# A change to a kernel

A Trainium2 kernel in Tile for eight cores. Each change is traced through the code before it is run; then its result is given, and at the end why.

## The kernel

This version passes the check below.

~~~python
from contextlib import ExitStack
import ml_dtypes
import numpy as np
from concourse import mybir
from concourse.libnrt import PhysicalAddress, get_dma_mask_from_physical, logical_to_physical_core_id
BF = mybir.dt.bfloat16
FH = mybir.dt.float16
F32 = mybir.dt.float32
ALU = mybir.AluOpType
AF = mybir.ActivationFunctionType
ET = mybir.EngineType
P = 128
H = 16
HD = 8
ISC = float(1.0 / np.sqrt(8.0))
RT = float(np.sqrt(128.0))
def input_shard_spec():
    s = (("core_a", "core_b", "hbm"), None, None)
    return {"x": s, "ctx_1024": s}
def _tables():
    p = np.arange(P)
    mask4 = ((p[:, None] % 32) // 8 == np.arange(4)[None, :]).astype(np.float32)
    blk = ((p[:, None] // 8) == np.arange(H)[None, :]).astype(np.float32)
    sel = np.zeros((P, 8, P), np.float32)
    for a in range(8):
        for q in range(P):
            sel[2 * a + q // 64, a, q] = 1.0
    pos = 2 * (p % 64) + p // 64
    dec = 0.5 * np.exp(-0.1 * np.abs(pos[:, None] - pos[None, :]).astype(np.float32))
    bf = ml_dtypes.bfloat16
    return np.concatenate([mask4, blk], axis=1).astype(bf), sel.reshape(P, 1024).astype(bf), dec.astype(np.float32)
def _eps_cols():
    e = 128e-5
    a = np.float16(np.sqrt(e))
    if float(a) ** 2 > e:
        a = np.nextafter(a, np.float16(0))
    b = np.float16(np.sqrt(e - float(a) ** 2))
    return float(a), float(b)
def kernel(tc, ins, outs):
    nc = tc.nc
    out = outs[0]
    V, S, G, T = nc.vector, nc.scalar, nc.gpsimd, nc.tensor
    tb_np, sel_np, dec_np = _tables()
    tb_d = nc.inline_tensor(tb_np, name="c_tb")
    sel_d = nc.inline_tensor(sel_np, name="c_sel")
    dec_d = nc.inline_tensor(dec_np, name="c_dec")
    with (
        tc.sbuf_pool(name="const", bufs=1) as cp,
        tc.sbuf_pool(name="work", bufs=1) as wp,
        tc.sbuf_pool(name="exps", bufs=8) as ep,
        tc.psum_pool(name="sc", bufs=4) as scp,
        tc.psum_pool(name="mm", bufs=4) as mp,
        tc.manual_schedule(),
        ExitStack() as stack,
    ):
        def row(ap):
            return ap.rearrange("(o p) -> o p", o=1)
        def col(ap):
            return ap.rearrange("(p o) -> p o", o=1)
        A = lambda k: ins["L0_attn_" + k]
        X = lambda k: ins["L0_xattn_" + k]
        def load(eng, name, shape, src, dt=BF):
            t = cp.tile(shape, dt, name=name)
            eng.dma_start(out=t[:], in_=src)
            return t
        S.preload_act_table_set("silu_and_others")
        br = cp.tile([P, 672], BF, name="br")
        V.memset(br[:], 0.0)
        ones = cp.tile([P, 256], BF, name="ones")
        V.memset(ones[:], 1.0)
        qb = br[:, 0:512].rearrange("p (i q) -> p i q", i=4)
        apb = br[:, 512:544]
        xvrow = br[:, 544:672]
        sp, gp = nc.sync, nc.gpsimd
        x_sb = load(sp, "x_sb", [P, 2, P], ins["x"][:, :, :].rearrange("b t d -> t b d"))
        ident = cp.tile([P, P], BF, name="ident")
        G.memset(ident[:], 1.0)
        G.affine_select(out=ident[:], in_=ident[:], pattern=[[-1, P]], compare_op=ALU.is_equal, fill=0.0, base=0, channel_multiplier=1)
        Wek = load(sp, "Wek", [P, P], A("Wek")[:, :])
        Weq = load(sp, "Weq", [P, P], A("Weq")[:, :])
        gp.dma_start(out=qb[0:1, 1, :], in_=row(A("bek")[:]))
        gp.dma_start(out=qb[0:1, 0, :], in_=row(A("beq")[:]))
        tb = load(gp, "tb", [P, 20], tb_d[:, :])
        gp.dma_start(out=qb[0:1, 2, :], in_=row(A("bq")[:]))
        Wk = load(sp, "Wk", [P, P], A("Wk")[:, :])
        Wq = load(sp, "Wq", [P, P], A("Wq")[:, :])
        apw = cp.tile([32, P], BF, name="apw")
        sp.dma_start(out=apw[0:16, :], in_=A("amp_w")[:, :])
        sp.dma_start(out=apw[16:32, :], in_=A("ph_w")[:, :])
        gp.dma_start(out=apb[0:1, 0:16], in_=row(A("amp_b")[:]))
        gp.dma_start(out=apb[0:1, 16:32], in_=row(A("ph_b")[:]))
        dec = load(sp, "dec", [P, P], dec_d[:, :], F32)
        mixn = load(sp, "mixn", [P, HD], A("mix_w").rearrange("h o d -> (h o) d"))
        Wv = load(sp, "Wv", [P, P], A("Wv")[:, :])
        bvc = load(gp, "bvc", [P, 1], col(A("bv")[:]))
        mbc = load(gp, "mbc", [P, 1], A("mix_b")[:, :].rearrange("h (d o) -> (h d) o", o=1))
        bd = cp.tile([P, H, HD], BF, name="bd")
        G.tensor_tensor(bd[:], mixn[:].unsqueeze(1).to_broadcast([P, H, HD]), tb[:, 4:20].unsqueeze(2).to_broadcast([P, H, HD]), ALU.mult)
        boc = load(gp, "boc", [P, 1], col(A("bo")[:]))
        Wo = load(sp, "Wo", [P, P], A("Wo")[:, :])
        c_sb = load(sp, "c_sb", [P, 2, P], ins["ctx_1024"][:, :, :].rearrange("b t d -> t b d"))
        xWk = load(sp, "xWk", [P, P], X("Wk")[:, :])
        xWv = load(sp, "xWv", [P, P], X("Wv")[:, :])
        lnb = load(sp, "lnb", [P, P], row(A("ln_b")[:]).to_broadcast([P, P]))
        lng = load(sp, "lng", [P, P], row(A("ln_g")[:]).to_broadcast([P, P]))
        xWq = load(sp, "xWq", [P, P], X("Wq")[:, :])
        xWo = load(sp, "xWo", [P, P], X("Wo")[:, :])
        gw = load(sp, "gw", [16, P], ins["L0_ffn_gate_w"][:, :])
        w2 = load(sp, "w2", [P, 8, P], ins["L0_ffn_w2"][:, :, :].rearrange("(a e) i o -> (e i) a o", e=2))
        sel = load(sp, "sel", [P, 8, P], sel_d[:, :].rearrange("e (a q) -> e a q", a=8))
        w1 = load(sp, "w1", [P, 16, 64], ins["L0_ffn_w1"][:, :, :].rearrange("e h i -> h e i"))
        w3 = load(sp, "w3", [P, 16, 64], ins["L0_ffn_w3"][:, :, :].rearrange("e h i -> h e i"))
        pid = cp.tile([P, P], BF, name="pid")
        V.tensor_copy(pid[:].rearrange("p (s t) -> p s t", s=2), ident[:].rearrange("p (t s) -> p s t", s=2))
        nhz = cp.tile([P, 2], F32, name="nhz")
        V.memset(nhz[:, 0:1], -0.5)
        V.memset(nhz[:, 1:2], 0.0)
        nhalf = nhz[:, 0:1]
        vaug = wp.tile([P, 2, H, 9], FH, name="vaug")
        V.memset(vaug[:, :, :, 8:9], 1.0)
        v2aug = wp.tile([P, 2, H, 9], FH, name="v2aug")
        V.memset(v2aug[:, :, :, 8:9], 1.0)
        ea, eb = _eps_cols()
        epsc = cp.tile([P, 2], FH, name="epsc")
        V.memset(epsc[:], 0.0)
        V.memset(epsc[0:1, 0:1], ea)
        V.memset(epsc[0:1, 1:2], eb)
        em = [wp.tile([P, P], BF, name=f"em{b}") for b in range(2)]
        for b in range(2):
            V.memset(em[b][:], 0.0)
        every = wp.tile([64, 2, 8, 256], BF, name="every")
        V.memset(every[:, 0], 0.0)
        S.copy(every[:, 1].rearrange("p r f -> p (r f)").bitcast(F32), nhz[0:64, 1:2].to_broadcast([64, 1024]))
        def tps(srcs, name="ps_t", dt=BF, idn=None):
            ps = mp.tile([P, len(srcs), P], dt, name=name, tag="mm")
            for i, s in enumerate(srcs):
                T.transpose(ps[:, i, : s.shape[0]], s, ident[: s.shape[0], : s.shape[0]])
            return ps
        def flat(t):
            return t.rearrange("p a b -> p (a b)")
        identh = cp.tile([P, P], FH, name="identh")
        V.tensor_copy(identh[:], ident[:])
        cen = cp.tile([P, P], BF, name="cen")
        V.tensor_scalar(cen[:], ident[:], -1.0 / P, None, ALU.add)
        cenh = cp.tile([P, P], FH, name="cenh")
        V.tensor_scalar(cenh[:], ident[:], -1.0 / P, None, ALU.add)
        xT = cp.tile([P, 2, P], BF, name="xT")
        xTf = flat(xT[:])
        psx = mp.tile([P, 2, P], F32, name="psx", tag="mm")
        for b in range(2):
            T.matmul(psx[:, b, :], lhsT=x_sb[:, b, :], rhs=pid[:], start=True, stop=True)
        V.tensor_copy(xT[:], psx[:])
        wA = cp.tile([P, 2, P], BF, name="wA")
        ps = tps([Wek[:], Weq[:]])
        S.copy(wA[:], ps[:])
        maskrep = cp.tile([P, 4, P], FH, name="maskrep")
        V.tensor_copy(maskrep[:], tb[:, 0:4].unsqueeze(2).to_broadcast([P, 4, P]))
        pek = scp.tile([P, 256], F32, name="pek", tag="sc")
        peq = scp.tile([P, 256], F32, name="peq", tag="sc")
        for i, t in ((1, pek), (0, peq)):
            T.matmul(t[:], lhsT=qb[:, i, :], rhs=ones[:], start=True, stop=False, skip_group_check=True)
        for i, t in ((0, pek), (1, peq)):
            T.matmul(t[:], lhsT=wA[:, i, :], rhs=xTf, start=False, stop=True, skip_group_check=True)
        ekT = wp.tile([P, 256], FH, name="ekT")
        eqT = wp.tile([P, 256], FH, name="eqT")
        qT = wp.tile([P, 256], FH, name="qT")
        kT = wp.tile([P, 256], FH, name="kT")
        eqm = [wp.tile([P, 4, P], FH, name=f"eqm{b}") for b in range(2)]
        qm = [wp.tile([P, 4, P], FH, name=f"qm{b}") for b in range(2)]
        q2m = [wp.tile([P, 4, P], FH, name=f"q2m{b}") for b in range(2)]
        def masked(eng, dst, src):
            eng.tensor_tensor(dst[:], src.unsqueeze(1).to_broadcast([P, 4, P]), maskrep[:], ALU.mult)
        masked(V, eqm[0], peq[:, 0:P])
        S.copy(ekT[:], pek[:])
        wA2 = cp.tile([P, 2, P], BF, name="wA2")
        ps = tps([Wk[:], Wq[:]])
        S.copy(wA2[:], ps[:])
        ps = tps([apw[:]])
        apT = cp.tile([P, 32], BF, name="apT")
        S.copy(apT[:], ps[:, 0, 0:32])
        S.copy(eqT[:, P:256], peq[:, P:256])
        pq_ = mp.tile([P, 2, 256], F32, name="pq_", tag="mm")
        idc = cp.tile([P, 2, H, HD], BF, name="idc")
        idf = idc[:].rearrange("p a h d -> p (a h d)")
        i8 = ident[:].rearrange("p (h d) -> p h d", d=8)
        rv = cp.tile([P, 384], BF, name="rv")
        sct = {}
        ctxt = {}
        def hslice(j):
            return slice(32 * j, 32 * j + 32)
        def E(b, j):
            sc = scp.tile([P, 4, P], F32, name="sc", tag="sc")
            sct[b, j] = sc
            T.matmul(sc[:], lhsT=ekT[hslice(j), b * P : b * P + P], rhs=eqm[b][hslice(j)], start=True, stop=False, skip_group_check=True)
        def M(b, j):
            sc = sct[b, j]
            V.tensor_tensor(sc[:], sc[:], dec[:].unsqueeze(1).to_broadcast([P, 4, P]), ALU.mult)
        exs = {}
        def SM(b, j):
            sc = sct[b, j]
            T.matmul(sc[:], lhsT=kT[hslice(j), b * P : b * P + P], rhs=qm[b][hslice(j)], start=False, stop=True, skip_group_check=True)
        def EX(b, j):
            ex = ep.tile([P, 4, P], BF, name="ex")
            exs[b, j] = ex
            S.activation(ex[:], sct[b, j][:], AF.Exp, scale=ISC)
        def AVn(b):
            ctxt[b] = mp.tile([P, H, 9], F32, name="ctx", tag="mm")
        def AV(b, j, va):
            for h in range(4):
                T.matmul(ctxt[b][:, 4 * j + h, :], lhsT=exs[b, j][:, h, :], rhs=va[:, b, 4 * j + h, :], start=True, stop=True)
        def CS(b):
            for j in range(4):
                sc = scp.tile([P, 4, P], F32, name="sc", tag="sc")
                T.matmul(sc[:], lhsT=k2T[hslice(j), b * P : b * P + P], rhs=q2m[b][hslice(j)], start=True, stop=True, skip_group_check=True)
                sct[b, j] = sc
        def CX(b, j):
            ex = ep.tile([P, 4, P], BF, name="ex")
            exs[b, j] = ex
            S.activation(ex[:], sct[b, j][:], AF.Exp, scale=ISC)
        rall = wp.tile([P, 4, H], F32, name="rall")
        t12 = wp.tile([P, 2, 2, H, HD], F32, name="t12")
        D = {}
        def n1(b, slot, name):
            ctx = ctxt[b]
            r = rall[:, slot, :]
            V.reciprocal(r, ctx[:, :, 8:9].rearrange("p h o -> p (h o)"))
            cn = wp.tile([P, H, HD], FH, name="cn_" + name)
            V.tensor_tensor(cn[:], ctx[:, :, 0:8], r.unsqueeze(2).to_broadcast([P, H, HD]), ALU.mult)
            D["cn", name] = cn
        def nT(name):
            pt = mp.tile([P, P], FH, name="pt", tag="mm")
            T.transpose(pt[:], D["cn", name][:].rearrange("p h d -> p (h d)"), identh[:])
            D["pt", name] = pt
        def n2(name, eng=None):
            ct = wp.tile([P, P], FH, name="ct_" + name)
            (S.copy if eng is S else V.tensor_copy)(ct[:], D["pt", name][:])
            D["ct", name] = ct
        def opre(name, res_l, res_r, bc):
            po = mp.tile([P, 130], F32, name="po", tag="mm")
            T.matmul(po[:, 128:130], lhsT=ones[:, 0:P], rhs=epsc[:], start=True, stop=True, skip_group_check=True)
            T.matmul(po[:, 0:P], lhsT=res_l, rhs=res_r, start=True, stop=False, skip_group_check=True)
            T.matmul(po[:, 0:P], lhsT=bc[:].to_broadcast([P, P]), rhs=cen[:], start=False, stop=False, skip_group_check=True)
            D["po", name] = po
        def opr(name, wo):
            T.matmul(D["po", name][:, 0:P], lhsT=D["ct", name][:], rhs=wo, start=False, stop=True, skip_group_check=True)
        def rstd(name):
            po = D["po", name]
            junk = wp.tile([P, 130], BF, name="jk_" + name)
            ss = wp.tile([P, 1], F32, name="ss_" + name)
            S.activation(junk[:], po[:], AF.Square, accum_out=ss[:])
            rs = wp.tile([P, 1], F32, name="rs_" + name)
            G.tensor_tensor(rs[:], ss[:], nhalf, ALU.pow)
            D["rs", name] = rs
        x1T = wp.tile([P, 2, P], FH, name="x1T")
        x2T = wp.tile([P, 2, P], FH, name="x2T")
        res = wp.tile([P, 2, P], BF, name="res")
        def z1(b):
            z = wp.tile([P, P], F32, name=f"z{b}")
            V.tensor_tensor(z[:], D["po", f"s{b}"][:, 0:P], lngs[:], ALU.mult)
            D["z", b] = z
        def z2(b):
            z = D["z", b]
            V.scalar_tensor_tensor(z[:], z[:], D["rs", f"s{b}"][:], xb[:, b, :], ALU.mult, ALU.add)
        def z3(b):
            st = wp.tile([P, 6], F32, name=f"st{b}")
            V.bn_stats(st[:], D["z", b][:])
            D["st", b] = st
        def z4(b):
            mv = wp.tile([P, 2], F32, name=f"mv{b}")
            V.bn_aggr(mv[:], D["st", b][:])
            D["mv", b] = mv
        def z5(b):
            ve = wp.tile([P, 1], F32, name=f"ve{b}")
            V.tensor_scalar(ve[:], D["mv", b][:, 1:2], 1e-5, None, ALU.add)
            r2 = wp.tile([P, 1], F32, name=f"r2{b}")
            G.tensor_tensor(r2[:], ve[:], nhalf, ALU.pow)
            D["r2", b] = r2
        def x1n(b):
            x1 = wp.tile([P, P], FH, name=f"x1{b}")
            V.tensor_scalar(x1[:], D["z", b][:], D["mv", b][:, 0:1], D["r2", b][:], ALU.subtract, ALU.mult)
            pt = mp.tile([P, P], FH, name="pt", tag="mm")
            T.transpose(pt[:], x1[:], identh[:])
            D["pt", f"x1{b}"] = pt
        def x1t(b):
            V.tensor_copy(x1T[:, b, :], D["pt", f"x1{b}"][:])
            pq2 = mp.tile([P, P], F32, name="pq2", tag="mm")
            T.matmul(pq2[:], lhsT=qb[:, 3, :], rhs=ones[:, 0:P], start=True, stop=False)
            T.matmul(pq2[:], lhsT=xWqT[:], rhs=x1T[:, b, :], start=False, stop=True)
            D["pq2", b] = pq2
        def q2(b):
            masked(V, q2m[b], D["pq2", b][:])
        def x2n(b):
            x2 = wp.tile([P, P], FH, name=f"x2{b}")
            V.tensor_scalar(x2[:], D["po", f"c{b}"][:, 0:P], D["rs", f"c{b}"][:], RT, ALU.mult, ALU.mult)
            pt = mp.tile([P, P], FH, name="pt", tag="mm")
            T.transpose(pt[:], x2[:], identh[:])
            D["pt", f"x2{b}"] = pt
        def x2t(b):
            V.tensor_copy(x2T[:, b, :], D["pt", f"x2{b}"][:])
        def g1(b):
            pl = mp.tile([P, 16], F32, name="pl", tag="mm")
            T.matmul(pl[:], lhsT=x2T[:, b, :], rhs=gwT[:], start=True, stop=True)
            m8 = wp.tile([P, 8], F32, name=f"m8{b}")
            V.max(m8[:], pl[:])
            t = wp.tile([P, 16], F32, name=f"t{b}")
            S.activation(t[:], pl[:], AF.Tanh, scale=-1.0, bias=m8[:, 0:1])
            D["g", b] = (pl, m8, t)
        def g2(b):
            pl, m8, t = D["g", b]
            dn = wp.tile([P, 16], F32, name=f"dn{b}")
            V.tensor_scalar(dn[:], t[:], 1.0, None, ALU.add)
            V.reciprocal(dn[:], dn[:])
            V.scalar_tensor_tensor(dn[:], t[:], 1.0, dn[:], ALU.subtract, ALU.mult)
            ev = wp.tile([P, 16], F32, name=f"ev{b}")
            sm = wp.tile([P, 1], F32, name=f"sm{b}")
            V.scalar_tensor_tensor(ev[:], pl[:], m8[:, 3:4], dn[:], ALU.is_ge, ALU.mult, accum_out=sm[:])
            V.reciprocal(sm[:], sm[:])
            V.tensor_scalar(em[b][:, 0:16], ev[:], sm[:], None, ALU.mult)
        def g3(b):
            pt = mp.tile([P, P], BF, name="pt", tag="mm")
            T.transpose(pt[:], em[b][:], ident[:])
            scT = wp.tile([P, P], BF, name=f"scT{b}")
            V.tensor_copy(scT[:], pt[:])
            D["scT", b] = scT
        def gu(b, c):
            for n, w in (("g", w1), ("u", w3)):
                t = scp.tile([P, 4, P], F32, name=n, tag="sc")
                D[n, b, c] = t
                for k in range(4):
                    a = 4 * c + k
                    T.matmul(t[:, k, :], lhsT=w[:, 2 * a : 2 * a + 2, :].rearrange("p e i -> p (e i)"), rhs=x2T[:, b, :], start=True, stop=True)
        def silu(b, c):
            sg = wp.tile([P, 4, P], BF, name=f"sg{b}{c}")
            S.activation(sg[:], D["g", b, c][:], AF.Silu)
            D["sg", b, c] = sg
        def uev(b, c):
            ue = wp.tile([P, 4, P], BF, name=f"ue{b}{c}")
            S.copy(ue[:], D["u", b, c][:])
            D["ue", b, c] = ue
        def mulu(b, c):
            sg = D["sg", b, c]
            u = D["ue", b, c] if ("ue", b, c) in D else D["u", b, c]
            V.tensor_tensor(sg[:], sg[:], u[:], ALU.mult)
        def pbm(b, c):
            pb = mp.tile([P, 4, P], F32, name="pb", tag="mm")
            for k in range(4):
                T.matmul(pb[:, k, :], lhsT=sel[:, 4 * c + k, :], rhs=D["scT", b][:], start=True, stop=True)
            D["pb", b, c] = pb
        def actm(b, c):
            act = wp.tile([P, 4, P], BF, name=f"act{b}{c}")
            V.tensor_tensor(act[:], D["sg", b, c][:], D["pb", b, c][:], ALU.mult)
            D["act", b, c] = act
        def fpre(b):
            po = mp.tile([P, 130], F32, name="po", tag="mm")
            T.matmul(po[:, 128:130], lhsT=ones[:, 0:P], rhs=epsc[:], start=True, stop=True, skip_group_check=True)
            T.matmul(po[:, 0:P], lhsT=x2T[:, b, :], rhs=cenh[:], start=True, stop=False, skip_group_check=True)
            D["po", f"f{b}"] = po
        def w2m(b, c):
            po = D["po", f"f{b}"]
            for k in range(4):
                T.matmul(po[:, 0:P], lhsT=D["act", b, c][:, k, :], rhs=w2c[:, 4 * c + k, :], start=False, stop=c == 1 and k == 3, skip_group_check=True)
        def fin(b):
            V.tensor_scalar(res[:, b, :], D["po", f"f{b}"][:, 0:P], D["rs", f"f{b}"][:], RT, ALU.mult, ALU.mult)
        def send(b):
            recv = cc.sems[b]
            for arm in tc.SwitchCoreId([ET.Pool], n=128):
                rank = arm.logical % 8
                base = arm.logical - rank
                phys = [logical_to_physical_core_id(base + r, arm.node_id_4, trn_type="TRN2") for r in range(8)]
                masks = [get_dma_mask_from_physical(p, phys[0]) for p in phys]
                pa = PhysicalAddress.from_phys(phys[0])
                for i in range(2):
                    cc.remote_dma(every[:, b, rank, i * P : i * P + P], res[64 * i : 64 * i + 64, b, :], remote_sem=recv,
                                  pid=pa.pnc, routing_id=pa.rid, dma_engine_mask=masks[rank])
                if rank == 0:
                    cc.wait_inc(recv, 2 * sum(bin(m).count("1") for m in masks), acquire=[every[:]])
            ov = out[:, :, :].rearrange("(r b) (p s) d -> b p r (s d)", b=2, s=2)
            st = (nc.scalar if b else nc.sync).dma_start(out=ov[b], in_=every[:, b])
            if b == 1:
                tc.declare_no_dep(st.ins, D["store"], reason="the two stores write disjoint rows of out")
            D["store"] = st.ins
        cc = stack.enter_context(tc.collective(replica_groups=[list(range(8))], shared_outs=[every[:]], sems=2))
        T.matmul(pq_[:, 1, :], lhsT=wA2[:, 0, :], rhs=xTf, start=True, stop=True, skip_group_check=True)
        T.matmul(pq_[:, 0, :], lhsT=wA2[:, 1, :], rhs=xTf, start=True, stop=False, skip_group_check=True)
        T.matmul(pq_[:, 0, :], lhsT=qb[:, 2, :], rhs=ones[:], start=False, stop=True, skip_group_check=True)
        pap = mp.tile([P, 2, 2, 16], F32, name="pap", tag="mm")
        E(0, 0)
        for b in range(2):
            o = pap[:, b].rearrange("p a h -> p (a h)")
            T.matmul(o, lhsT=xT[:, b, :], rhs=apT[:], start=True, stop=False, skip_group_check=True)
            T.matmul(o, lhsT=ones[:, 0:P], rhs=apb, start=False, stop=True, skip_group_check=True)
        for j in range(1, 4):
            E(0, j)
        S.copy(kT[:], pq_[:, 1, :])
        ta = wp.tile([P, 2, 16], F32, name="ta")
        th = wp.tile([P, 2, 16], F32, name="th")
        s1 = wp.tile([P, 2, 16], F32, name="s1")
        s2 = wp.tile([P, 2, 16], F32, name="s2")
        S.copy(qT[:], pq_[:, 0, :])
        S.activation(th[:], pap[:, :, 1, :], AF.Tanh)
        S.activation(ta[:], pap[:, :, 0, :], AF.Tanh, scale=0.5)
        S.activation(s1[:], th[:], AF.Sin, scale=3.1415925)
        S.activation(s2[:], th[:], AF.Sin, scale=3.1415925 / 2)
        S.preload_act_table_set("exp_and_others")
        V.tensor_copy(idf[:, 0:P], ident[:])
        V.tensor_copy(idc[:, 1, :, 1:8], i8[:, :, 0:7])
        V.tensor_copy(idc[:, 1, :, 0:1], i8[:, :, 7:8])
        V.tensor_copy(rv[:, 0:P], ident[:])
        M(0, 0)
        masked(G, eqm[1], eqT[:, P:256])
        gp.dma_start(out=qb[0:1, 3, :], in_=row(X("bq")[:]))
        gp.dma_start(out=xvrow[0:1, :], in_=row(X("bv")[:]))
        xboc = load(gp, "xboc", [P, 1], col(X("bo")[:]))
        psm = mp.tile([P, 256], F32, name="psm", tag="mm")
        T.matmul(psm[:], lhsT=bd[:].rearrange("p h d -> p (h d)"), rhs=idf, start=True, stop=True)
        masked(V, qm[0], qT[:, 0:P])
        SM(0, 0)
        M(0, 1)
        EX(0, 0)
        S.copy(rv[:, P:384], psm[:])
        M(0, 2)
        SM(0, 1)
        EX(0, 1)
        M(0, 3)
        SM(0, 2)
        psv = mp.tile([P, 384], F32, name="psv", tag="mm")
        T.matmul(psv[:], lhsT=Wv[:], rhs=rv[:], start=True, stop=True)
        E(1, 0)
        masked(V, qm[1], qT[:, P:256])
        wV = cp.tile([P, 384], FH, name="wV")
        S.copy(wV[:], psv[:])
        EX(0, 2)
        c12 = wp.tile([P, 2, 2, 16], F32, name="c12")
        aa = wp.tile([P, 2, 16], F32, name="aa")
        G.tensor_scalar(aa[:], ta[:], 1.0, 0.15, ALU.add, ALU.mult)
        G.tensor_tensor(s2[:], s2[:], s2[:], ALU.mult)
        G.tensor_scalar(s2[:], s2[:], -2.0, 1.0, ALU.mult, ALU.add)
        G.tensor_tensor(c12[:, :, 0, :], s2[:], aa[:], ALU.mult)
        G.tensor_tensor(c12[:, :, 1, :], s1[:], aa[:], ALU.mult)
        SM(0, 3)
        EX(0, 3)
        pvs = [mp.tile([P, 384], F32, name="pv", tag="mm") for _ in range(2)]
        def pvpre(b):
            pv = pvs[b]
            T.matmul(pv[:], lhsT=bvc[:].to_broadcast([P, P]), rhs=rv[:], start=True, stop=False, skip_group_check=True)
            T.matmul(pv[:, 128:384], lhsT=mbc[:].to_broadcast([P, P]), rhs=idf, start=False, stop=False, skip_group_check=True)
        def pvm(b):
            T.matmul(pvs[b][:], lhsT=xT[:, b, :], rhs=wV[:], start=False, stop=True, skip_group_check=True)
        def vmix1(b):
            V.tensor_tensor(t12[:, b], pvs[b][:, 128:384].rearrange("p (a h d) -> p (a h) d", a=2, d=8),
                            c12[:, b].rearrange("p a h -> p (a h)").unsqueeze(2).to_broadcast([P, 32, 8]), ALU.mult)
            G.tensor_tensor(t12[:, b, 0], t12[:, b, 0], t12[:, b, 1], ALU.add)
        def vmix3(b):
            V.tensor_tensor(vaug[:, b, :, 0:8], pvs[b][:, 0:128].rearrange("p (h d) -> p h d", d=8), t12[:, b, 0], ALU.add)
        pvpre(0)
        pvm(0)
        M(1, 0)
        E(1, 1)
        vmix1(0)
        SM(1, 0)
        EX(1, 0)
        M(1, 1)
        vmix3(0)
        E(1, 2)
        SM(1, 1)
        EX(1, 1)
        M(1, 2)
        E(1, 3)
        AVn(0)
        for j in range(4):
            AV(0, j, vaug)
        SM(1, 2)
        EX(1, 2)
        pvpre(1)
        pvm(1)
        M(1, 3)
        n1(0, 0, "s0")
        vmix1(1)
        SM(1, 3)
        EX(1, 3)
        wOc = cp.tile([P, P], FH, name="wOc")
        psw = mp.tile([P, P], F32, name="psw", tag="mm")
        T.matmul(psw[:], lhsT=Wo[:], rhs=cen[:], start=True, stop=True)
        nT("s0")
        S.copy(wOc[:], psw[:])
        n2("s0")
        vmix3(1)
        opre("s0", xT[:, 0, :], cen[:], boc)
        opr("s0", wOc[:])
        rstd("s0")
        lngs = cp.tile([P, P], F32, name="lngs")
        G.tensor_scalar(lngs[:], lng[:], RT, None, ALU.mult)
        psb = mp.tile([P, 2, P], F32, name="psb", tag="mm")
        T.matmul(psb[:], lhsT=pid[:], rhs=x_sb[:], start=True, stop=False)
        T.matmul(psb[:], lhsT=ident[:], rhs=lnb[:].unsqueeze(1).to_broadcast([P, 2, P]), start=False, stop=True)
        xb = wp.tile([P, 2, P], F32, name="xb")
        S.copy(xb[:], psb[:])
        z1(0)
        AVn(1)
        for j in range(4):
            AV(1, j, vaug)
        wB = cp.tile([P, 2, P], BF, name="wB")
        ps = tps([xWk[:], xWv[:]])
        S.copy(wB[:], ps[:])
        cT = cp.tile([P, 2, P], BF, name="cT")
        ps = tps([c_sb[:, 0, :], c_sb[:, 1, :]])
        S.copy(cT[:], ps[:])
        z2(0)
        n1(1, 1, "s1")
        z3(0)
        nT("s1")
        z4(0)
        z5(0)
        n2("s1")
        opre("s1", xT[:, 1, :], cen[:], boc)
        opr("s1", wOc[:])
        rstd("s1")
        psw = tps([xWq[:]])
        xWqT = cp.tile([P, P], BF, name="xWqT")
        S.copy(xWqT[:], psw[:, 0, :])
        pk2 = mp.tile([P, 256], F32, name="pk2", tag="mm")
        T.matmul(pk2[:], lhsT=wB[:, 0, :], rhs=flat(cT[:]), start=True, stop=True)
        k2T = wp.tile([P, 256], FH, name="k2T")
        S.copy(k2T[:], pk2[:])
        w2s = cp.tile([P, 8], F32, name="w2s")
        V.tensor_reduce(w2s[:, 0:2], w2[:, 0:2], mybir.AxisListType.X, ALU.add)
        x1n(0)
        z1(1)
        x1t(0)
        z2(1)
        z3(1)
        q2(0)
        z4(1)
        z5(1)
        CS(0)
        pv2 = mp.tile([P, 2, P], F32, name="pv2", tag="mm")
        for b in range(2):
            T.matmul(pv2[:, b, :], lhsT=ones[:, 0:P], rhs=xvrow, start=True, stop=False, skip_group_check=True)
            T.matmul(pv2[:, b, :], lhsT=cT[:, b, :], rhs=wB[:, 1, :], start=False, stop=True, skip_group_check=True)
        V.tensor_copy(v2aug[:, :, :, 0:8], pv2[:].rearrange("p b (h d) -> p b h d", d=8))
        V.tensor_reduce(w2s[:, 2:4], w2[:, 2:4], mybir.AxisListType.X, ALU.add)
        for j in range(4):
            CX(0, j)
        x1n(1)
        x1t(1)
        q2(1)
        V.tensor_reduce(w2s[:, 4:8], w2[:, 4:8], mybir.AxisListType.X, ALU.add)
        AVn(0)
        for j in range(4):
            AV(0, j, v2aug)
        CS(1)
        xWoc = cp.tile([P, P], FH, name="xWoc")
        psw = mp.tile([P, P], F32, name="psw", tag="mm")
        T.matmul(psw[:], lhsT=xWo[:], rhs=cen[:], start=True, stop=True)
        S.copy(xWoc[:], psw[:])
        psw = tps([gw[:]])
        gwT = cp.tile([P, 16], BF, name="gwT")
        S.activation(gwT[:], psw[:, 0, 0:16], AF.Copy, scale=0.5)
        n1(0, 2, "c0")
        nT("c0")
        n2("c0")
        opre("c0", x1T[:, 0, :], cenh[:], xboc)
        opr("c0", xWoc[:])
        V.tensor_scalar(w2s[:], w2s[:], 1.0 / P, None, ALU.mult)
        CX(1, 0)
        CX(1, 1)
        rstd("c0")
        w2c = cp.tile([P, 8, P], FH, name="w2c")
        G.tensor_tensor(w2c[:], w2[:], w2s[:].unsqueeze(2).to_broadcast([P, 8, P]), ALU.subtract)
        CX(1, 2)
        CX(1, 3)
        S.preload_act_table_set("silu_and_others")
        x2n(0)
        AVn(1)
        for j in range(4):
            AV(1, j, v2aug)
        x2t(0)
        n1(1, 3, "c1")
        g1(0)
        nT("c1")
        gu(0, 0)
        n2("c1")
        opre("c1", x1T[:, 1, :], cenh[:], xboc)
        opr("c1", xWoc[:])
        gu(0, 1)
        silu(0, 0)
        rstd("c1")
        uev(0, 0)
        g2(0)
        g3(0)
        x2n(1)
        x2t(1)
        pbm(0, 0)
        silu(0, 1)
        uev(0, 1)
        g1(1)
        mulu(0, 0)
        gu(1, 0)
        actm(0, 0)
        pbm(0, 1)
        silu(1, 0)
        uev(1, 0)
        gu(1, 1)
        g2(1)
        mulu(0, 1)
        g3(1)
        pbm(1, 0)
        silu(1, 1)
        uev(1, 1)
        actm(0, 1)
        fpre(0)
        w2m(0, 0)
        w2m(0, 1)
        mulu(1, 0)
        actm(1, 0)
        pbm(1, 1)
        rstd("f0")
        mulu(1, 1)
        fpre(1)
        w2m(1, 0)
        actm(1, 1)
        fin(0)
        send(0)
        w2m(1, 1)
        rstd("f1")
        fin(1)
        send(1)
~~~

## The check

Each version is built for the chip and then run in the instruction-level simulator with its race detector on. The run must end, and the outputs must be finite and agree with the reference within bounds. A version can fail by a data race, a semaphore race, a deadlock, NaN or inf, wrong values, a read of memory that it has not written, or a refusal by the build. The simulator fills memory that was never written with NaN and refuses most reads of bytes that still belong to an earlier tile. Tile gives a tile its slot at its first write; tiles of one tag take their slots in the order in which the code first writes them, while other ready work may be reordered; a deadlock over slots is found when the kernel is built.

## Change 1, to the kernel above

~~~diff
--- before.py
+++ after.py
@@ -96,7 +96,6 @@
         mbc = load(gp, "mbc", [P, 1], A("mix_b")[:, :].rearrange("h (d o) -> (h d) o", o=1))
         bd = cp.tile([P, H, HD], BF, name="bd")
         G.tensor_tensor(bd[:], mixn[:].unsqueeze(1).to_broadcast([P, H, HD]), tb[:, 4:20].unsqueeze(2).to_broadcast([P, H, HD]), ALU.mult)
-        boc = load(gp, "boc", [P, 1], col(A("bo")[:]))
         Wo = load(sp, "Wo", [P, P], A("Wo")[:, :])
         c_sb = load(sp, "c_sb", [P, 2, P], ins["ctx_1024"][:, :, :].rearrange("b t d -> t b d"))
         xWk = load(sp, "xWk", [P, P], X("Wk")[:, :])
@@ -106,6 +105,10 @@
         xWq = load(sp, "xWq", [P, P], X("Wq")[:, :])
         xWo = load(sp, "xWo", [P, P], X("Wo")[:, :])
         gw = load(sp, "gw", [16, P], ins["L0_ffn_gate_w"][:, :])
+        boc = load(sp, "boc", [P, 1], col(A("bo")[:]))
+        sp.dma_start(out=qb[0:1, 3, :], in_=row(X("bq")[:]))
+        sp.dma_start(out=xvrow[0:1, :], in_=row(X("bv")[:]))
+        xboc = load(sp, "xboc", [P, 1], col(X("bo")[:]))
         w2 = load(sp, "w2", [P, 8, P], ins["L0_ffn_w2"][:, :, :].rearrange("(a e) i o -> (e i) a o", e=2))
         sel = load(sp, "sel", [P, 8, P], sel_d[:, :].rearrange("e (a q) -> e a q", a=8))
         w1 = load(sp, "w1", [P, 16, 64], ins["L0_ffn_w1"][:, :, :].rearrange("e h i -> h e i"))
@@ -153,6 +156,14 @@
         wA = cp.tile([P, 2, P], BF, name="wA")
         ps = tps([Wek[:], Weq[:]])
         S.copy(wA[:], ps[:])
+        idc = cp.tile([P, 2, H, HD], BF, name="idc")
+        idf = idc[:].rearrange("p a h d -> p (a h d)")
+        i8 = ident[:].rearrange("p (h d) -> p h d", d=8)
+        rv = cp.tile([P, 384], BF, name="rv")
+        V.tensor_copy(idf[:, 0:P], ident[:])
+        V.tensor_copy(idc[:, 1, :, 1:8], i8[:, :, 0:7])
+        V.tensor_copy(idc[:, 1, :, 0:1], i8[:, :, 7:8])
+        V.tensor_copy(rv[:, 0:P], ident[:])
         maskrep = cp.tile([P, 4, P], FH, name="maskrep")
         V.tensor_copy(maskrep[:], tb[:, 0:4].unsqueeze(2).to_broadcast([P, 4, P]))
         pek = scp.tile([P, 256], F32, name="pek", tag="sc")
@@ -180,10 +191,6 @@
         S.copy(apT[:], ps[:, 0, 0:32])
         S.copy(eqT[:, P:256], peq[:, P:256])
         pq_ = mp.tile([P, 2, 256], F32, name="pq_", tag="mm")
-        idc = cp.tile([P, 2, H, HD], BF, name="idc")
-        idf = idc[:].rearrange("p a h d -> p (a h d)")
-        i8 = ident[:].rearrange("p (h d) -> p h d", d=8)
-        rv = cp.tile([P, 384], BF, name="rv")
         sct = {}
         ctxt = {}
         def hslice(j):
@@ -381,55 +388,36 @@
             D["store"] = st.ins
         cc = stack.enter_context(tc.collective(replica_groups=[list(range(8))], shared_outs=[every[:]], sems=2))
         T.matmul(pq_[:, 1, :], lhsT=wA2[:, 0, :], rhs=xTf, start=True, stop=True, skip_group_check=True)
-        T.matmul(pq_[:, 0, :], lhsT=wA2[:, 1, :], rhs=xTf, start=True, stop=False, skip_group_check=True)
-        T.matmul(pq_[:, 0, :], lhsT=qb[:, 2, :], rhs=ones[:], start=False, stop=True, skip_group_check=True)
         pap = mp.tile([P, 2, 2, 16], F32, name="pap", tag="mm")
-        E(0, 0)
         for b in range(2):
             o = pap[:, b].rearrange("p a h -> p (a h)")
             T.matmul(o, lhsT=xT[:, b, :], rhs=apT[:], start=True, stop=False, skip_group_check=True)
             T.matmul(o, lhsT=ones[:, 0:P], rhs=apb, start=False, stop=True, skip_group_check=True)
-        for j in range(1, 4):
-            E(0, j)
+        T.matmul(pq_[:, 0, :], lhsT=wA2[:, 1, :], rhs=xTf, start=True, stop=False, skip_group_check=True)
+        T.matmul(pq_[:, 0, :], lhsT=qb[:, 2, :], rhs=ones[:], start=False, stop=True, skip_group_check=True)
+        E(0, 0)
+        E(0, 1)
+        psm = mp.tile([P, 256], F32, name="psm", tag="mm")
+        T.matmul(psm[:], lhsT=bd[:].rearrange("p h d -> p (h d)"), rhs=idf, start=True, stop=True)
+        E(0, 2)
+        E(0, 3)
         S.copy(kT[:], pq_[:, 1, :])
         ta = wp.tile([P, 2, 16], F32, name="ta")
         th = wp.tile([P, 2, 16], F32, name="th")
         s1 = wp.tile([P, 2, 16], F32, name="s1")
         s2 = wp.tile([P, 2, 16], F32, name="s2")
-        S.copy(qT[:], pq_[:, 0, :])
         S.activation(th[:], pap[:, :, 1, :], AF.Tanh)
         S.activation(ta[:], pap[:, :, 0, :], AF.Tanh, scale=0.5)
         S.activation(s1[:], th[:], AF.Sin, scale=3.1415925)
         S.activation(s2[:], th[:], AF.Sin, scale=3.1415925 / 2)
+        S.copy(qT[:], pq_[:, 0, :])
         S.preload_act_table_set("exp_and_others")
-        V.tensor_copy(idf[:, 0:P], ident[:])
-        V.tensor_copy(idc[:, 1, :, 1:8], i8[:, :, 0:7])
-        V.tensor_copy(idc[:, 1, :, 0:1], i8[:, :, 7:8])
-        V.tensor_copy(rv[:, 0:P], ident[:])
-        M(0, 0)
-        masked(G, eqm[1], eqT[:, P:256])
-        gp.dma_start(out=qb[0:1, 3, :], in_=row(X("bq")[:]))
-        gp.dma_start(out=xvrow[0:1, :], in_=row(X("bv")[:]))
-        xboc = load(gp, "xboc", [P, 1], col(X("bo")[:]))
-        psm = mp.tile([P, 256], F32, name="psm", tag="mm")
-        T.matmul(psm[:], lhsT=bd[:].rearrange("p h d -> p (h d)"), rhs=idf, start=True, stop=True)
-        masked(V, qm[0], qT[:, 0:P])
-        SM(0, 0)
-        M(0, 1)
-        EX(0, 0)
-        S.copy(rv[:, P:384], psm[:])
-        M(0, 2)
-        SM(0, 1)
-        EX(0, 1)
-        M(0, 3)
-        SM(0, 2)
+        G.tensor_copy(rv[:, P:384], psm[:])
         psv = mp.tile([P, 384], F32, name="psv", tag="mm")
         T.matmul(psv[:], lhsT=Wv[:], rhs=rv[:], start=True, stop=True)
-        E(1, 0)
-        masked(V, qm[1], qT[:, P:256])
         wV = cp.tile([P, 384], FH, name="wV")
-        S.copy(wV[:], psv[:])
-        EX(0, 2)
+        G.tensor_copy(wV[:], psv[:])
+        masked(G, eqm[1], eqT[:, P:256])
         c12 = wp.tile([P, 2, 2, 16], F32, name="c12")
         aa = wp.tile([P, 2, 16], F32, name="aa")
         G.tensor_scalar(aa[:], ta[:], 1.0, 0.15, ALU.add, ALU.mult)
@@ -437,8 +425,12 @@
         G.tensor_scalar(s2[:], s2[:], -2.0, 1.0, ALU.mult, ALU.add)
         G.tensor_tensor(c12[:, :, 0, :], s2[:], aa[:], ALU.mult)
         G.tensor_tensor(c12[:, :, 1, :], s1[:], aa[:], ALU.mult)
-        SM(0, 3)
-        EX(0, 3)
+        M(0, 0)
+        masked(V, qm[0], qT[:, 0:P])
+        SM(0, 0)
+        M(0, 1)
+        EX(0, 0)
+        M(0, 2)
         pvs = [mp.tile([P, 384], F32, name="pv", tag="mm") for _ in range(2)]
         def pvpre(b):
             pv = pvs[b]
@@ -446,14 +438,23 @@
             T.matmul(pv[:, 128:384], lhsT=mbc[:].to_broadcast([P, P]), rhs=idf, start=False, stop=False, skip_group_check=True)
         def pvm(b):
             T.matmul(pvs[b][:], lhsT=xT[:, b, :], rhs=wV[:], start=False, stop=True, skip_group_check=True)
+        pvpre(0)
+        SM(0, 1)
+        EX(0, 1)
+        M(0, 3)
+        E(1, 0)
+        SM(0, 2)
+        pvm(0)
+        masked(V, qm[1], qT[:, P:256])
+        EX(0, 2)
+        SM(0, 3)
+        EX(0, 3)
         def vmix1(b):
             V.tensor_tensor(t12[:, b], pvs[b][:, 128:384].rearrange("p (a h d) -> p (a h) d", a=2, d=8),
                             c12[:, b].rearrange("p a h -> p (a h)").unsqueeze(2).to_broadcast([P, 32, 8]), ALU.mult)
             G.tensor_tensor(t12[:, b, 0], t12[:, b, 0], t12[:, b, 1], ALU.add)
         def vmix3(b):
             V.tensor_tensor(vaug[:, b, :, 0:8], pvs[b][:, 0:128].rearrange("p (h d) -> p h d", d=8), t12[:, b, 0], ALU.add)
-        pvpre(0)
-        pvm(0)
         M(1, 0)
         E(1, 1)
         vmix1(0)
@@ -466,26 +467,26 @@
         EX(1, 1)
         M(1, 2)
         E(1, 3)
+        pvpre(1)
+        pvm(1)
+        SM(1, 2)
+        EX(1, 2)
+        vmix1(1)
+        M(1, 3)
+        SM(1, 3)
+        EX(1, 3)
         AVn(0)
         for j in range(4):
             AV(0, j, vaug)
-        SM(1, 2)
-        EX(1, 2)
-        pvpre(1)
-        pvm(1)
-        M(1, 3)
-        n1(0, 0, "s0")
-        vmix1(1)
-        SM(1, 3)
-        EX(1, 3)
         wOc = cp.tile([P, P], FH, name="wOc")
         psw = mp.tile([P, P], F32, name="psw", tag="mm")
         T.matmul(psw[:], lhsT=Wo[:], rhs=cen[:], start=True, stop=True)
+        n1(0, 0, "s0")
+        vmix3(1)
+        S.copy(wOc[:], psw[:])
+        opre("s0", xT[:, 0, :], cen[:], boc)
         nT("s0")
-        S.copy(wOc[:], psw[:])
         n2("s0")
-        vmix3(1)
-        opre("s0", xT[:, 0, :], cen[:], boc)
         opr("s0", wOc[:])
         rstd("s0")
         lngs = cp.tile([P, P], F32, name="lngs")
~~~

### Trace

1. Hunks, in order.
   - Hunk 1: the `gp` load of `boc` is removed.
   - Hunk 2: `boc`, `qb[0:1, 3, :]`, `xvrow[0:1, :]` and `xboc` become `sp` transfers, issued after `gw`. Shapes are [P,1], [1,P], [1,P] and [P,1].
   - Hunk 3: `idc`, `idf`, `i8` and `rv` are allocated after the `wA` copy, and their four VectorE fills move there too.
   - Hunk 4: the old allocations are removed.
   - Hunk 5: `pap` matmuls move ahead of the `pq_[:, 0, :]` pair. `psm` (tag "mm") is written between E(0,1) and E(0,2). `qT` is copied after the Sin activations. The copies into `rv[:, P:384]` and `wV` change from `S.copy` to `G.tensor_copy`. `masked(G, eqm[1], ...)` follows them.
   - Hunk 6: M(0,0) through M(0,2), `qm[0]`, SM(0,0) and EX(0,0) move after the `c12` work.
   - Hunk 7: `pvpre(0)` and `pvm(0)` are interleaved with SM(0,1) to SM(0,3), E(1,0) and `qm[1]`.
   - Hunk 8: `pvpre(1)`, `pvm(1)` and `vmix1(1)` come before `AVn(0)`. `n1`, `vmix3(1)` and the `wOc` copy are reordered, and `opre("s0")` now precedes `nT("s0")`.

2. Hunks 1 and 2: do the moved loads still write their bytes before the first read? `V.memset(br[:], 0.0)` stands far above `sp.dma_start(out=qb[0:1, 3, :], ...)`, so the zero fill precedes the row write, and Tile orders the overlap. The first reader of `qb[:, 3, :]` is `pq2` in `x1t(0)`. `boc` is first read by `opre("s0", ...)`, `xboc` by `opre("c0", ...)` and `xvrow` by the `pv2` matmuls. All four reads come later in the code. A DMA with a cast would have to be issued from GpSimd, and the dtypes of these biases are not printed. `lnb` and every weight already go through `sp` into bf16 tiles, but that does not settle the bias dtypes. The point stays slightly open and nothing is concluded from it.

3. Hunks 3 and 4: are the names and data present? `ident` is written by `G.memset` and `G.affine_select` long before. `idc` copies plane 0 from `ident`, columns 1:8 of plane 1 from `i8[:, :, 0:7]`, and column 0 from `i8[:, :, 7:8]`, which together fill all 256 columns. `rv[:, 0:P]` gets `ident`; columns 128 to 383 await `psm`. Both tiles live in a `bufs=1` pool under their own names, as earlier, so space does not grow. `psm` reads `idf` after these fills. Closed.

4. Hunk 5, PSUM slots of tag "sc" (four). First writes are `pek`, `peq`, sc(0,0), sc(0,1), then sc(0,2) in `pek`'s slot and sc(0,3) in `peq`'s. `pek` is freed by the `ekT` copy; `peq` by `masked(V, eqm[0], ...)` and the `eqT` copy. All three stand above E(0,2). E(1,0) takes the slot of sc(0,0), freed by EX(0,0), which needs only SM(0,0), issued earlier on TensorE. E(1,1) needs EX(0,1), whose SM(0,1) is also earlier. No cycle.

5. Slots of tag "mm" (four). The order is `psx`, three `ps` tiles, `pq_`, `pap`, `psm`, `psv`, pv0, pv1, ctx0, `psw`, `po`, `pt`. pv0, pv1, ctx0 and `psw` take the slots of `pq_`, `pap`, `psm` and `psv`. `pq_`'s is freed by the `kT` and `qT` copies, `pap`'s by the two Tanh activations, and `psm`'s by the copy into `rv`. `psv`'s is freed by the copy into `wV`. `po` takes pv0's, freed by `vmix3(0)`, and `pt` needs one more: ctx0's is freed by `n1`, and pv1's by `vmix3(1)`, which now precedes `nT`. Does any freeing instruction sit behind the TensorE work it would release? `vmix3(1)` needs `pvm(1)` and the GpSimd add, both earlier. So there is no slot cycle, provided the copies that free `psm` and `psv` can execute at all.

6. Those copies are next. The line is `G.tensor_copy(rv[:, P:384], psm[:])`, with `psm = mp.tile([P, 256], F32, name="psm", tag="mm")`. `mp` is `tc.psum_pool(name="mm", bufs=4)`, so the source operand is a PSUM tile. `G` is `nc.gpsimd` by `V, S, G, T = nc.vector, nc.scalar, nc.gpsimd, nc.tensor`. Is there any indirection that could route this to another engine? `G` is not the engine-agnostic handle, so the instruction is fixed to GpSimd. The Trainium skill, on its PSUM page, states that GpSimd has no PSUM read or write port and that any GpSimd instruction with a PSUM operand is refused by the compiler back end's verifier. This line meets that rule with no condition on shape, dtype or timing.

7. The second copy, `G.tensor_copy(wV[:], psv[:])`, has `psv = mp.tile([P, 384], F32, name="psv", tag="mm")` as its source, so it is the same fault again. Do other GpSimd lines touch PSUM? `masked(G, eqm[1], eqT[:, P:256])` reads `eqT` and `maskrep`, both SBUF. The `aa`, `s2` and `c12` lines read `ta`, `s1` and `s2` from `wp`. The GpSimd half of `vmix1` adds two planes of `t12`, also SBUF; the part that reads `pvs[b]` is on VectorE. `rstd` and `z5` give GpSimd only SBUF columns. The offending instructions are therefore exactly the two copies, formerly on ScalarE, which may read PSUM.

8. Hunk 6: do the moved readers have their producers? `masked(V, qm[0], qT[:, 0:P])` follows the `qT` copy. M(0,0) multiplies sc(0,0) after E(0,0), SM(0,0) accumulates after M(0,0), and EX(0,0) follows SM(0,0). In that bank E's `start=True` sets the written bits, VectorE leaves them alone, and SM with `start=False` adds onto the product. Order of meaning is intact.

9. Hunk 7: `pvpre(0)` reads all of `rv`, after the copy in step 6, and starts pv0 over 384 columns; `pvm(0)` adds `xT` times `wV`. E(1,0) reads `eqm[1]`, written by the GpSimd `masked` above it. SM(1,0) reads `qm[1]`, written above it.

10. Hunk 8: `AV(0, j, vaug)` follows `vmix3(0)` and EX(0,0..3). `AV(1, j, vaug)` follows `vmix3(1)`. `opr("s0", ...)` reads `ct` from `n2` and `wOc` from its copy, both above it. In `po`, the `start=True` for columns 128:130 finishes before the group in columns 0:128 starts, and nothing accumulates across that clear. No fault here.

11. Weighing. The reordering of slots, accumulation and loads gives no cycle and no missing producer; the bias dtype on `sp` is the only loose end, and it too would show at build. The two GpSimd reads of PSUM are certain on every schedule and stand before anything runs. The forecast is that the build refuses the kernel at `G.tensor_copy(rv[:, P:384], psm[:])`.

Verdict before the run: the build refuses it (chance of passing: 2 in 100).

### Result

The version was refused by the build.

~~~text
ValueError: I-293 (InstTensorCopy): ins[0], tensor 'psm_276', is in PSUM, which the Pool engine (nc.gpsimd) cannot read or write, and the compiler refuses it. Issue this instruction on nc.vector or nc.scalar, or give it a tensor in SBUF
~~~

## Why change 1 failed

Another version passed the same check. Against the failing version (the hunks that bear on the fault; 2 others are left out):

~~~diff
--- before.py
+++ after.py
@@ -395,10 +395,13 @@
             T.matmul(o, lhsT=ones[:, 0:P], rhs=apb, start=False, stop=True, skip_group_check=True)
         T.matmul(pq_[:, 0, :], lhsT=wA2[:, 1, :], rhs=xTf, start=True, stop=False, skip_group_check=True)
         T.matmul(pq_[:, 0, :], lhsT=qb[:, 2, :], rhs=ones[:], start=False, stop=True, skip_group_check=True)
-        E(0, 0)
-        E(0, 1)
         psm = mp.tile([P, 256], F32, name="psm", tag="mm")
         T.matmul(psm[:], lhsT=bd[:].rearrange("p h d -> p (h d)"), rhs=idf, start=True, stop=True)
+        V.tensor_copy(rv[:, P:384], psm[:])
+        E(0, 0)
+        psv = mp.tile([P, 384], F32, name="psv", tag="mm")
+        T.matmul(psv[:], lhsT=Wv[:], rhs=rv[:], start=True, stop=True)
+        E(0, 1)
         E(0, 2)
         E(0, 3)
         S.copy(kT[:], pq_[:, 1, :])
@@ -410,13 +413,10 @@
         S.activation(ta[:], pap[:, :, 0, :], AF.Tanh, scale=0.5)
         S.activation(s1[:], th[:], AF.Sin, scale=3.1415925)
         S.activation(s2[:], th[:], AF.Sin, scale=3.1415925 / 2)
+        wV = cp.tile([P, 384], FH, name="wV")
+        S.copy(wV[:], psv[:])
         S.copy(qT[:], pq_[:, 0, :])
         S.preload_act_table_set("exp_and_others")
-        G.tensor_copy(rv[:, P:384], psm[:])
-        psv = mp.tile([P, 384], F32, name="psv", tag="mm")
-        T.matmul(psv[:], lhsT=Wv[:], rhs=rv[:], start=True, stop=True)
-        wV = cp.tile([P, 384], FH, name="wV")
-        G.tensor_copy(wV[:], psv[:])
         masked(G, eqm[1], eqT[:, P:256])
         c12 = wp.tile([P, 2, 2, 16], F32, name="c12")
         aa = wp.tile([P, 2, 16], F32, name="aa")
~~~

The cause is `G.tensor_copy(rv[:, P:384], psm[:])`. `G` is `nc.gpsimd`, and `psm` comes from `mp`, opened as `tc.psum_pool(name="mm", bufs=4)`, so the instruction's source is in PSUM. The message names that operand: `ins[0], tensor 'psm_276'`, in an `InstTensorCopy` on the Pool engine. The deciding rule is that GpSimd can neither read nor write PSUM. It is stated by the message itself and by the Trainium skill's PSUM page, and it depends on no shape, dtype or order.

`G.tensor_copy(wV[:], psv[:])` breaks the same rule, since `psv` is allocated from `mp` too. The message names only the first copy; that the second would be refused on its own is not run. In the earlier passing kernel both copies were `S.copy`, and ScalarE may read PSUM, which is what protected them.

The repair puts the first copy on `V.tensor_copy(rv[:, P:384], psm[:])` and the second on `S.copy(wV[:], psv[:])`, and deletes both `G` lines. That is a cure, because no GpSimd instruction touches `psm` or `psv` any longer. The earlier placing of `psv` in the code is not what removes the refusal.

On a chip. The build refuses this version, so no program exists and nothing reaches a chip.

The trace in hindsight. Step 6 decided it: it took the pool of `psm`, the binding of `G` and the PSUM rule, and arrived at the very line that the message names. Step 7 found the second copy, on `psv`, and the passing version no longer has it; its claim that the offending instructions are "exactly the two copies" holds when every `G` line is checked, `lngs` and `w2c` included.



Step 2 left the unprinted bias dtypes of the `sp` transfers open. The printed hunks of the repair do not touch those transfers, but two hunks are left out, so what is printed does not close that doubt. This run does not test the slot counts in steps 4 and 5, since the build stopped first.

To carry over. When a change moves a copy from ScalarE or VectorE to `nc.gpsimd`, trace every operand to the pool that allocated it: a tile from a `psum_pool` is refused, whatever its shape or order.
